# Cross-attention gating with top-k thresholds, followed by a routed mixture of experts

A Trainium2 kernel in raw Bass, and a series of changes to it. Each change is traced through the code, then its result is given.

For each of four batches the kernel forms similarity scores, searches a threshold per row, builds sigmoid gates in `A`, adds the gated result to a normalised `x` as `x1`, normalises that to `xn2` and routes every token to four of sixteen experts. Pool scatters token slots to `slot_d`, and the sync engine stores `xn2` to `xn_d` and the bias-corrected base rows to `acc_d`. The second half walks tiles of 128 slots: it gathers rows, multiplies them with weights split into high and low parts, scales the result and accumulates it into `acc_d`, which is copied to `out` at the end. `base_out` is the same buffer as `xn2`, and the PSUM banks are shared by several uses. Counted semaphores order the engines and the DMA transfers.

## The inputs

The reference program's inputs, by name, type and shape:

~~~text
x: float32 [4, 512, 512]
ctx_512: float32 [4, 512, 128]
L0_xattn_Wq: float32 [128, 128]
L0_xattn_Wk: float32 [128, 128]
L0_xattn_gamma_raw: float32 []
L0_ffn_router_weight: float32 [16, 512]
L0_ffn_router_bias: float32 [16]
L0_ffn_gate_up_proj: float32 [16, 512, 1024]
L0_ffn_gate_up_proj_bias: float32 [16, 1024]
L0_ffn_down_proj: float32 [16, 512, 512]
L0_ffn_down_proj_bias: float32 [16, 512]
~~~

## The kernel

This version passes the check below. Parts that the changes do not touch are left out, as marked.

~~~python
import concourse.bass as bass
from concourse import mybir
from contextlib import ExitStack
P = 128
NB, N, H = 4, 512, 512
C = 128
HEADS = 4
E, TOP_K, D = 16, 4, 512
RT = N // P
NT = NB * RT
TOKENS = NB * N
HC = H // P
KEEP = max(1, int(N * 0.3))
SIM_SCALE = 1.0 / ((C // HEADS) ** 0.5 * HEADS)
ALPHA, LIMIT = 1.702, 7.0
EPS = 1e-5
NEG = -3.0e38
GAINS = (0.8, 0.7, 0.6, 0.5, 0.4, 0.3)
QUANTILE, DENSITY = 0.54, 0.345
AIM = KEEP - 4.5
BIG = 2.0 ** 100
UNROLL = 4
FROZEN = UNROLL
EARLY = NB - 1
TILES = -(-(TOKENS * TOP_K // P + E - 1 + FROZEN) // UNROLL) * UNROLL
SLOTS = E * TOKENS
GU = 2 * D
WIDE = GU + H
TABLE = TILES + 4
LAPS = TILES // UNROLL
SURE = TOKENS * TOP_K // P // UNROLL - 1
FIELDS = {"expert": (0, 4, E - 1), "buffer": (0, 1, 1), "early_0": (4, 1, 1), "early_1": (5, 1, 1),
# ... lines 33 to 35 left out
HALF = HC // 2
BD_ROWS = 64 + E
RAW = (32 * HALF + 16, 32 * HALF)
def xattn_moe_kernel(nc, x, ctx_in, wq, wk, gamma_raw, rw, rb, gup, gupb, dwn, dwnb, out):
    f32r = mybir.dt.float32r
    fp32, u32, i32 = mybir.dt.float32, mybir.dt.uint32, mybir.dt.int32
    ALU = mybir.AluOpType
    ACT = mybir.ActivationFunctionType
    AX = mybir.AxisListType
    x_v = x.rearrange("b (r p) h -> p (b r) h", p=P)
    ctx_v = ctx_in.rearrange("b (r p) c -> p (b r) c", p=P)
    out_v = out.rearrange("b n h -> (b n) h")
    gup_v = gup.rearrange("e (c p) d -> e p c d", p=P)
    dwn_v = dwn.rearrange("e (c p) h -> e p c h", p=P)
    xn_d = nc.dram_tensor("xn_rows", [TOKENS + P, H], fp32, kind="Internal").ap()
    acc_d = nc.dram_tensor("acc_rows", [TOKENS + P, H], fp32, kind="Internal").ap()
    slot_d = nc.dram_tensor("slot_rows", [SLOTS + P, 2], u32, kind="Internal").ap()
    ctx = ExitStack()
    with ctx:
        def sb(name, shape, dt=fp32):
            return ctx.enter_context(nc.sbuf_tensor(name, shape, dt))
        def sem(name):
            return ctx.enter_context(nc.semaphore(name))
        banks = [ctx.enter_context(nc.psum_tensor(f"bank{i}", [P, 512], fp32)) for i in range(2)]
        bank67 = [ctx.enter_context(nc.psum_tensor(f"bank{i}", [P, 512], fp32)) for i in range(2, 4)]
        psG = [ctx.enter_context(nc.psum_tensor(f"gate_up_ps{i}", [P, GU], fp32)) for i in range(2)]
        ps_q, ps_k = banks
        ps_s = bank67
        ps_t = [psG[0][:, 0:512], psG[0][:, 512:1024]]
        ps_m = psG[1][:, 512:1024]
        ps_logit = ps_m[:, 0:RT * E]
        ps_rank = ps_m[:, 64:64 + RT * E]
        ps_rw = ps_m[:, 128:128 + HC * E]
        ps_cnt = ps_m[:, 192:192 + E]
        ps_ok = psG[1][:, 0:RT]
        ps_scT = [ps_t[0][0:BD_ROWS, :]] * EARLY + [bank67[1][0:BD_ROWS, :]]
        ps_bias = [[bank67[0][:], bank67[1][:], psG[1][:, 0:512], ps_m]] * EARLY + [
            [bank67[0][:], banks[1][:], bank67[1][:], ps_m]]
        ps_x, ps_h = banks
        ps_y = bank67
        raw_w = sb("raw_w", [P, HC, WIDE])
        bgu = sb("bgu", [P, 3, GU])
        gslot = sb("gslot", [P, UNROLL, 2], u32)
        aslot = sb("aslot", [P, UNROLL, 2], u32)
        ident = sb("ident", [P, P])
        tile_tab = sb("tile_tab", [1, 2, TABLE], i32)
        laps_tab = sb("laps_tab", [1, 1], i32)
        slot_i = sb("slot_i", [P, NT * TOP_K], u32)
        payload = sb("payload", [P, NT * TOP_K, 2], u32)
        at = -(-nc.sbuf_base // 64) * 64
        half_bytes = 2 * HC * WIDE * 4
        tile_bytes = 4 * (UNROLL * H + 4 * H + GU + 4 * D + 2 * D + 4 * D + 2 * H)
        area = sb("area", [P, (2 * half_bytes + tile_bytes) // 4 + 16])
        def placed(name, shape, offset, dt=fp32):
            n = 4
            for d in shape[1:]:
                n *= d
            free[0] = offset + n
            return nc.alloc_sbuf_tensor_at(name, shape, dt, offset=offset)
        free = [at]
        def tile_sb(name, shape, dt=fp32):
            return placed(name, shape, free[0], dt)
# ... lines 98 to 110 left out
        yb = tile_sb("yb", [P, 2, H])
        x_sb = placed("x_sb", [P, NT, H], at + half_bytes)
        ctxT, qT, kT = tile_sb("ctxT", [P, N]), tile_sb("qT", [P, N]), tile_sb("kT", [P, N])
        wq_sb, wk_sb = tile_sb("wq_sb", [P, C]), tile_sb("wk_sb", [P, C])
# ... lines 115 to 119 left out
        A = placed("A", [P, RT, N], xh_at)
# ... lines 121 to 175 left out
        onehot = sb("onehot", [P, RT, E])
        before = sb("before", [P, NT + 1, E])
        dense = sb("dense", [P, RT, E])
        dense_s = sb("dense_s", [P, RT, BD_ROWS])
        denseT = sb("denseT", [BD_ROWS, RT * P], f32r)
        pos = sb("pos", [P, RT, E])
        posk = sb("posk", [P, RT, TOP_K])
        base_out = xn2
        near = sb("near", [P, 5])
        turns = sb("turns", [P, 2, E])
# ... lines 186 to 193 left out
        S = {}
        for name in ("const_in", "ctx_in_s", "ctx_rest_in", "pad_out", "pool_c", "dve_c", "zeroed", "bd_in", "bd_high", "bd_split", "dense_high", "dense_split", "wT_ps", "wT_done", "gam_done",
                     "ctxT_ps", "ctxT_done", "q_ps", "k_ps", "qk_done", "s_ps", "s_done", "sig_done",
                     "a_done", "at_ps", "x1_done", "var1", "sd1", "aff1", "base_done", "var2", "sd2", "aff2",
                     "xn2_done", "xn2_out", "xt_ps", "xt_done", "logit_ps", "dl_done", "ex_done", "hot_done",
                     "rank_ps", "dense_done", "scT_ps", "scT_done", "bd_ps", "bo_done", "acc_out", "slots_done",
                     "payload_done", "scat", "chain", "words_done", "cnt_read", "table_in", "table_done", "guess_done", "counted", "moved", "ok_done", "ok_ps",
                     "raw_in0", "raw_in1", "hi_done", "lo_done", "xT_ps", "xh_done", "xl_done", "gu_ps", "gu_read", "gc_done", "sg_done",
                     "h_done", "hT_ps", "hh_done", "hl_done", "y_ps", "y_done", "added",
                     "gated", "fin", "all_added", "achain", "pchain", "turn"):
            S[name] = sem(name)
        x_in = [sem(f"x_in{b}") for b in range(NB)]
        gslot_in = [sem(f"gslot_in{k}") for k in range(UNROLL)]
        aslot_in = [sem(f"aslot_in{k}") for k in range(UNROLL)]
        gathered = [sem(f"gathered{k}") for k in range(UNROLL)]
        def known(T, below=1):
            return isinstance(T, int) and T < below
        def word(eng, row, T):
            if known(T, FROZEN) and row == 0:
                return 0
            cell = tile_tab[0:1, row, T:T + 1] if isinstance(T, int) else tile_tab[0:1, row, bass.ds(T, 1)]
            return eng.value_load(cell, min_val=0, max_val=(1 << 24) - 1)
        def field(eng, value, name):
            at_bit, bits, most = FIELDS[name]
            if isinstance(value, int):
                return (value >> at_bit) & ((1 << bits) - 1)
            return nc.s_assert_within(eng.snap((value >> at_bit) & ((1 << bits) - 1)), 0, most,
                                      skip_runtime_bounds_check_because="the table is built within these bounds")
        def final_lap(eng):
            return eng.value_load(laps_tab[0:1, 0:1], min_val=SURE, max_val=LAPS - 1)
        def slot_count(T, k):
            return 16 * ((T - k) // UNROLL + 1) if isinstance(T, int) else 4 * (T - k) + 16
        block = ctx.enter_context(nc.Block())
        @block.sync
        def _(sp):
# ... lines 229 to 233 left out
            sp.dma_start(gam[:, 0:1], gamma_raw.rearrange("(a e) -> a e", a=1).broadcast_to([P, 1])).then_inc(S["const_in"], 16)
            sp.dma_start(ctx_sb[:, RT:NT, :], ctx_v[:, RT:NT, :]).then_inc(S["ctx_rest_in"], 16)
            for b in range(NB):
                sp.dma_start(x_sb[:, b * RT:(b + 1) * RT, :], x_v[:, b * RT:(b + 1) * RT, :]).then_inc(x_in[b], 16)
            sp.wait_ge(S["zeroed"], 2)
            for row in (0, 32, 64):
                sp.dma_start(bd_raw[row:row + E, :], dwnb).then_inc(S["bd_in"], 16)
            sp.wait_ge(S["dve_c"], 3)
            sp.dma_start(slot_d.rearrange("(p a) t -> p a t", p=P), pad_rows.bitcast(u32)).then_inc(S["pad_out"], 16)
            sp.dma_start(xn_d[TOKENS:TOKENS + P, :], zero_rows).then_inc(S["pad_out"], 16)
            sp.dma_start(acc_d[TOKENS:TOKENS + P, :], zero_rows).then_inc(S["pad_out"], 16)
            sp.dma_start(xn_d[EARLY * N:TOKENS, :].rearrange("(r p) h -> p r h", p=P),
                         zero_rows.unsqueeze(1).broadcast_to([P, RT, H])).then_inc(S["pad_out"], 16)
            def load_half(e, h, bias_at, trio=0, j=0):
                gate_up, down, bias = (gup_v[e], dwn_v[e], gupb[e:e + 1, :]) if isinstance(e, int) else (
                    gup_v[bass.ds(e, 1)].rearrange("a p c d -> p (a c) d"),
                    dwn_v[bass.ds(e, 1)].rearrange("a p c d -> p (a c) d"), gupb[bass.ds(e, 1), :])
                done, at = S[f"raw_in{h}"], RAW[h] * (e if isinstance(e, int) else j)
                for c in range(HALF * h, HALF * (h + 1)):
                    if c % HALF:
                        if not isinstance(e, int):
                            sp.wait_ge(done, 3 * RAW[h] * trio + at)
                        elif e >= 2:
                            sp.wait_ge(done, at)
                    sp.dma_start(raw_w[:, c, 0:GU], gate_up[:, c, :]).then_inc(done, 16)
                    sp.dma_start(raw_w[:, c, GU:WIDE], down[:, c, :]).then_inc(done, 16)
                    at += 32
                    if c == 0:
                        sp.dma_start(bgu[:, bias_at, :], bias.broadcast_to([P, GU])).then_inc(done, 16)
                        at += 16
            load_half(0, 0, 0)
            load_half(0, 1, 0)
            for b in range(NB):
                rows = slice(b * N, (b + 1) * N)
                if b >= 2:
                    sp.wait_ge(S["lo_done"], HALF * (b - 1))
                    load_half(1, b - 2, 1)
                if b == EARLY:
                    sp.wait_ge(S["scat"], 16 * RT * TOP_K * EARLY)
                    for k in range(FROZEN):
                        sp.dma_start(gslot[:, k, :], slot_d[k * P:(k + 1) * P, :]).then_inc(gslot_in[k], 16)
                        sp.dma_start(aslot[:, k, :], slot_d[k * P:(k + 1) * P, :]).then_inc(aslot_in[k], 16)
                sp.wait_ge(S["xn2_done"], RT * (b + 1))
                sp.dma_start(xn_d[rows, :].rearrange("(r p) h -> p r h", p=P), xn2[:]).then_inc(S["xn2_out"], 16)
                sp.wait_ge(S["bo_done"], RT * (b + 1))
                sp.dma_start(acc_d[rows, :].rearrange("(r p) h -> p r h", p=P), base_out[:]).then_inc(S["acc_out"], 16)
            sp.wait_ge(S["words_done"], 1)
            for row in range(2):
                sp.dma_start(tile_tab[0:1, row, :], words[0:TABLE, row:row + 1]).then_inc(S["table_in"], 16)
            sp.wait_ge(S["table_in"], 32)
            sp.wait_ge(S["scat"], 16 * RT * TOP_K * NB)
            for T in range(1, UNROLL):
                k = (T + 3) % UNROLL
                sp.wait_ge(gathered[k], 16)
                tile = field(sp, word(sp, 1, T), "slots_3")
                sp.dma_start(gslot[:, k, :], slot_d[bass.ds(tile * P, P), :]).then_inc(gslot_in[k], 16)
            for e in range(2, min(4, E)):
                for h in range(2):
                    sp.wait_ge(S["lo_done"], HC * (e - 1) + HALF * (h + 1))
                    load_half(e, h, e % 3)
            with sp.Fori(1, (E - 1) // 3) as trio:
                for j in range(1, 4):
                    for h in range(2):
                        sp.wait_ge(S["lo_done"], HC * 3 * trio + (HC * (j - 1) + HALF * (h + 1)))
                        load_half(3 * trio + j, h, j % 3, trio, j)
            sp.wait_ge(S["all_added"], 1)
            sp.dma_start(out_v, acc_d[0:TOKENS, :]).then_inc(S["fin"], 16)
            sp.wait_ge(S["fin"], 16)
        @block.gpsimd
        def _(pool):
            c = S["pool_c"]
            pool.memset(ident[:], 0.0).then_inc(c, 1)
            pool.memset(lower[:], 1.0).then_inc(c, 1)
            pool.memset(ones[:], 1.0).then_inc(c, 1)
            pool.wait_ge(c, 3)
            pool.affine_select(out=ident[:], in_=ident[:], compare_op=ALU.not_equal, fill=1.0, base=0,
                               pattern=[[-1, P]], channel_multiplier=1).then_inc(c, 1)
# ... lines 311 to 313 left out
            pool.iota(iota_e[:], pattern=[[1, E]], base=0, channel_multiplier=0, **kw).then_inc(c, 1)
            pool.iota(slot0_e[:], pattern=[[TOKENS, E]], base=0, channel_multiplier=0, **kw).then_inc(c, 1)
            pool.iota(token_id[:], pattern=[[P, NT]], base=0, channel_multiplier=1).then_inc(c, 1)
            pool.iota(pad_i, pattern=[[1, (SLOTS + P) // P]], base=0, channel_multiplier=1).then_inc(c, 1)
            pool.iota(near[:], pattern=[[1, 5]], base=-1, channel_multiplier=1, **kw).then_inc(c, 1)
# ... lines 319 to 323 left out
            n = [0]
            def link(ins):
                n[0] += 1
                ins.then_inc(S["pchain"], 1)
                pool.wait_ge(S["pchain"], n[0])
            scattered = [0]
            def scatter(batches, count):
                for k in range(scattered[0], min(scattered[0] + count, batches * RT * TOP_K)):
                    if k == 0:
                        pool.wait_ge(S["pad_out"], 64)
                    if k % (RT * TOP_K) == 0:
                        pool.wait_ge(S["payload_done"], k // (RT * TOP_K) + 1)
                    pool.indirect_dma_start(slot_d, bass.IndirectOffsetOnAxis(slot_i[:, k:k + 1], 0),
                                            payload[:, k, :], None).then_inc(S["scat"], 16)
                    scattered[0] += 1
            pool.wait_ge(S["bd_in"], 48)
            pool.tensor_copy(bd_sb[:], bd_raw[:]).then_inc(S["bd_high"], 1)
            pool.wait_ge(S["bd_high"], 1)
            pool.tensor_tensor(bd_sb[32:32 + E, :], bd_raw[32:32 + E, :], bd_sb[32:32 + E, :].bitcast(fp32),
                               ALU.subtract).then_inc(S["bd_split"], 1)
            pool.wait_ge(S["bd_split"], 1)
            for b in range(NB):
                for it, gain in enumerate(GAINS):
                    for h in range(2):
# ... lines 348 to 354 left out
                if b >= 2:
                    scatter(b - 1, RT * TOP_K)
                pool.wait_ge(S[f"raw_in{b // HALF}"], RAW[b // HALF])
                pool.tensor_copy(w[:, 0, 0, b, :], raw_w[:, b, :]).then_inc(S["hi_done"], 1)
                pool.wait_ge(S["hi_done"], b + 1)
                pool.tensor_tensor(w[:, 0, 1, b, :], raw_w[:, b, :], w[:, 0, 0, b, :].bitcast(fp32),
                                   ALU.subtract).then_inc(S["lo_done"], 1)
            scatter(EARLY, NT * TOP_K)
            pool.wait_ge(S["xn2_out"], 16 * EARLY)
            pool.wait_ge(S["ctxT_ps"], NB)
            def gather(T, k):
                pool.wait_ge(gslot_in[k], slot_count(T, k))
                if not known(T, UNROLL):
                    pool.wait_ge(S["xT_ps"], T - UNROLL + 1)
                pool.sem_inc(S["turn"], 1)
                pool.indirect_dma_start(xg[:, k, :], None, xn_d,
                                        bass.IndirectOffsetOnAxis(gslot[:, k, 0:1], 0)).then_inc(gathered[k], 16)
            def add(T, k):
                pool.wait_ge(S["y_done"], T + 1)
                if not known(T):
                    pool.wait_ge(S["added"], 16 * T)
                pool.sem_inc(S["turn"], 1)
                pool.indirect_dma_start(acc_d, bass.IndirectOffsetOnAxis(aslot[:, k, 0:1], 0),
                                        yb[:, k % 2, :], None, compute_op=ALU.add).then_inc(S["added"], 16)
            def step(T, k):
                gather(T + 2, (k + 2) % UNROLL)
                if not known(T):
                    add(T - 1, (k - 1) % UNROLL)
            for T in range(FROZEN):
                gather(T, T)
            scatter(NB, NT * TOP_K)
            pool.wait_ge(S["xn2_out"], 16 * NB)
            pool.wait_ge(S["acc_out"], 16 * NB)
            for T in range(1, FROZEN):
                if T + 2 >= FROZEN:
# ... lines 390 to 401 left out
            for k in range(2):
                pool.wait_ge(gathered[k], 16 * final + 32)
            pool.wait_ge(aslot_in[0], 16 * final + 32)
            pool.wait_ge(gslot_in[2], 16 * final + 32)
            pool.sem_inc(S["turn"], 1)
        @block.scalar
        def _(act):
            n = [0]
            def link(ins):
                n[0] += 1
                ins.then_inc(S["achain"], 1)
                act.wait_ge(S["achain"], n[0])
            act.wait_ge(S["const_in"], 80)
            nc.scalar.activation(gam[:, 1:2], gam[:, 0:1], ACT.Sigmoid).then_inc(S["gam_done"], 1)
            def ctx_copy(b):
                act.wait_ge(S["ctxT_ps"], b + 1)
                if b:
                    act.wait_ge(S["k_ps"], b)
                nc.scalar.copy(ctxT[:], ps_q[:]).then_inc(S["ctxT_done"], 1)
            def qk_copy(b):
                if b:
                    act.wait_ge(S["s_ps"], RT * b)
                act.wait_ge(S["q_ps"], b + 1)
                nc.scalar.copy(qT[:], ps_q[:]).then_inc(S["qk_done"], 1)
                act.wait_ge(S["k_ps"], b + 1)
                nc.scalar.copy(kT[:], ps_k[:]).then_inc(S["qk_done"], 1)
            def scores(b):
                for r in range(RT):
                    i = RT * b + r
                    act.wait_ge(S["s_ps"], i + 1)
                    if b >= 2:
                        act.wait_ge(S["a_done"], RT * (b - 1))
                    nc.scalar.copy(sim[:, b % 2, r, :], ps_s[i % 2][:]).then_inc(S["s_done"], 1)
            def deviations(b):
                act.wait_ge(S["var1"], b + 1)
                nc.scalar.activation(sd1[:], mv1[:, :, :, 1], ACT.Sqrt, bias=eps_c[:]).then_inc(S["sd1"], 1)
            def search(b):
                act.wait_ge(S["guess_done"], b + 1)
                if b:
                    act.wait_ge(S["counted"], RT * len(GAINS) * b)
                for it in range(len(GAINS)):
                    beside_search(b, it)
                    for r in range(RT):
                        if it and r % 2 == 0:
                            act.wait_ge(S["moved"], 2 * (len(GAINS) * b + it - 1) + r // 2 + 1)
                        nc.scalar.activation(junk[:, r, :], sim[:, b % 2, r, :], ACT.Sign, bias=nguess[:, b % 2, r:r + 1],
                                             accum_out=signs[:, b % 2, r:r + 1]).then_inc(S["counted"], 1)
            def gates(b):
                if b:
                    act.wait_ge(S["x1_done"], RT * b)
                    act.wait_ge(S["at_ps"], RT * b)
                else:
                    act.wait_ge(S["pad_out"], 64)
                for r in range(RT):
                    nc.scalar.activation(A[:, r, :], sim[:, b % 2, r, :], ACT.Sigmoid, scale=SIM_SCALE).then_inc(S["sig_done"], 1)
                act.wait_ge(S["aff1"], b + 1)
                for r in range(RT):
                    nc.scalar.activation(x_sb[:, RT * b + r, :], x_sb[:, RT * b + r, :], ACT.Identity,
                                         bias=b1[:, b % 2, r:r + 1], scale=s1[:, b % 2, r:r + 1]).then_inc(S["base_done"], 1)
            def norm(b):
                act.wait_ge(S["var2"], b + 1)
                nc.scalar.activation(sd[:], mv[:, :, 1], ACT.Sqrt, bias=eps_c[:]).then_inc(S["sd2"], 1)
                act.wait_ge(S["aff2"], b + 1)
                if b:
                    act.wait_ge(S["acc_out"], 16 * b)
                    act.wait_ge(S["xt_ps"], RT * b)
                for r in range(RT):
# ... lines 469 to 475 left out
            def exponentials(b):
                act.wait_ge(S["dl_done"], b + 1)
                nc.scalar.activation(ex[:], dl[:], ACT.Sigmoid).then_inc(S["ex_done"], 1)
                nc.scalar.activation(ex_n[:], dl[:], ACT.Sigmoid, scale=-1.0).then_inc(S["ex_done"], 1)
            def routed(b):
                act.wait_ge(S["scT_ps"], b + 1)
                if b:
                    act.wait_ge(S["bd_ps"], RT * b)
                nc.scalar.copy(denseT[:], ps_scT[b]).then_inc(S["scT_done"], 1)
# ... lines 485 to 506 left out
            for b in range(NB):
# ... lines 508 to 517 left out
                if b == NB - 2:
                    exponentials(b)
                    routed(b)
            def load_slots(tile, k, buf, done):
                act.dma_start(buf[:, k, :], slot_d[bass.ds(tile * P, P), :]).then_inc(done[k], 16)
            def high_x(T, k):
                act.wait_ge(S["xT_ps"], T + 1)
                if not known(T, 2):
                    act.wait_ge(S["gu_ps"], T - 1)
                nc.scalar.copy(xh[:, k % 2, :], ps_x[:]).then_inc(S["xh_done"], 1)
            def high_h(T, k):
                act.wait_ge(S["hT_ps"], T + 1)
                if not known(T, 2):
                    act.wait_ge(S["y_ps"], T)
                nc.scalar.copy(hh[:, k % 2, :], ps_h[:]).then_inc(S["hh_done"], 1)
            def sigmoid(T, k):
                act.wait_ge(S["gc_done"], T + 1)
                if not known(T):
                    act.wait_ge(S["h_done"], T)
                nc.scalar.activation(sg[:], gc[:], ACT.Sigmoid, scale=ALPHA).then_inc(S["sg_done"], 1)
            def scale_y(T, k):
                act.wait_ge(aslot_in[k], slot_count(T, k))
                act.wait_ge(S["y_ps"], T + 2)
                if not known(T, 2):
                    act.wait_ge(S["added"], 16 * (T - 1))
                nc.scalar.mul(yb[:, k % 2, :], ps_y[k % 2][:],
                              aslot[:, k, 1:2].bitcast(fp32)).then_inc(S["y_done"], 1)
            def split_first(h):
                act.wait_ge(S[f"raw_in{h}"], 2 * RAW[h])
                for c in range(HALF * h, HALF * (h + 1)):
                    nc.scalar.copy(w[:, 1, 0, c, :], raw_w[:, c, :]).then_inc(S["hi_done"], 1)
            def split_high(own, when):
                for h in range(2):
                    with act.If(field(act, own, f"{when}_{h}")):
                        buf = 1 - field(act, own, "buffer")
                        act.wait_ge(S[f"raw_in{h}"], RAW[h] * field(act, own, "expert") + 2 * RAW[h])
                        act.wait_ge(S["y_ps"], field(act, own, "start") + 1)
                        for c in range(HALF * h, HALF * (h + 1)):
                            nc.scalar.copy(w[:, bass.ds(buf, 1), 0, c, :].rearrange("p a d -> p (a d)"),
                                           raw_w[:, c, :]).then_inc(S["hi_done"], 1)
# ... lines 558 to 596 left out
        def _(pe):
            T_ = nc.tensor.transpose
# ... lines 599 to 619 left out
            def scores(b):
                pe.wait_ge(S["qk_done"], 2 * b + 2)
                if b >= 3:
                    pe.wait_ge(S["bo_done"], RT * (b - 2))
                for r in range(RT):
                    i = RT * b + r
                    if i >= 2:
                        pe.wait_ge(S["s_done"], i - 1)
                    nc.tensor.matmul(ps_s[i % 2][:], qT[:, r * P:(r + 1) * P], kT[:], start=True, stop=True).then_inc(S["s_ps"], 1)
            def router_products(b, r):
                pe.wait_ge(S["xt_done"], RT * b + r + 1)
                for c in range(HC):
                    last = nc.tensor.matmul(ps_logit[:, r * E:(r + 1) * E], xn2T[:, r, c * P:(c + 1) * P],
                                            rwT[:, c * E:(c + 1) * E], start=(c == 0), stop=(c == HC - 1))
                return last
            def count_ok(b):
                pe.wait_ge(S["ok_done"], b + 1)
                nc.tensor.matmul(ps_ok, ones[:], okv[:], start=True, stop=True).then_inc(S["ok_ps"], 1)
            def rank(b):
                pe.wait_ge(S["hot_done"], b + 1)
                if b >= EARLY - 1:
                    nc.tensor.matmul(ps_cnt, ones[:], before[:, (b + 1) * RT, :], start=True, stop=True)
                nc.tensor.matmul(ps_rank, lower[:], onehot[:].rearrange("p r e -> p (r e)"), start=True, stop=False)
                nc.tensor.matmul(ps_rank, ones[:], before[:, b * RT:(b + 1) * RT, :].rearrange("p r e -> p (r e)"),
                                 start=False, stop=True).then_inc(S["rank_ps"], 1)
            def scores_across(b):
                pe.wait_ge(S["dense_split"], b + 1)
                if b == 0:
                    pe.wait_ge(S["bd_split"], 1)
                if b == EARLY:
                    pe.wait_ge(S["s_done"], NT)
                for r in range(RT):
                    last = T_(ps_scT[b][:, r * P:(r + 1) * P], dense_s[:, r, :], ident[:])
                last.then_inc(S["scT_ps"], 1)
            def bias_rows(b):
                pe.wait_ge(S["scT_done"], b + 1)
                pe.wait_ge(S["s_done"], RT * min(b + 3, NB))
                for r in range(RT):
                    if b == EARLY and r == RT - 1:
                        pe.wait_ge(S["cnt_read"], 1)
                    nc.tensor.matmul(ps_bias[b][r], denseT[:, r * P:(r + 1) * P], bd_sb[:], start=True, stop=True).then_inc(S["bd_ps"], 1)
            for b in range(2):
                project(b)
                scores(b)
            count_ok(0)
            for b in range(NB):
                if b + 2 < NB:
                    project(b + 2)
                pe.wait_ge(S["a_done"], RT * (b + 1))
                if b:
                    pe.wait_ge(S["scT_done"], b)
                for r in range(RT):
                    i = RT * b + r
                    if i >= 2:
                        pe.wait_ge(S["x1_done"], i - 1)
                    for j in range(RT):
                        last = T_(ps_t[r % 2][:, j * P:(j + 1) * P], A[:, j, r * P:(r + 1) * P], ident[:])
                    last.then_inc(S["at_ps"], 1)
                if b + 2 < NB:
                    scores(b + 2)
                pe.wait_ge(S["x1_done"], RT * (b + 1))
                if b:
                    pe.wait_ge(S["payload_done"], b)
                    pe.wait_ge(S["bo_done"], RT * b)
                for r in range(RT):
                    i = RT * b + r
                    pe.wait_ge(S["xn2_done"], i + 1)
                    if i >= 2:
                        pe.wait_ge(S["xt_done"], i - 1)
                    for c in range(HC):
                        last = T_(ps_t[r % 2][:, c * P:(c + 1) * P], xn2[:, r, c * P:(c + 1) * P], ident[:])
                    last.then_inc(S["xt_ps"], 1)
                    if r:
                        router_products(b, r - 1)
                router_products(b, RT - 1).then_inc(S["logit_ps"], 1)
                if b + 1 < NB:
                    count_ok(b + 1)
                if b < EARLY:
                    rank(b)
                    scores_across(b)
                    bias_rows(b)
            pe.sem_inc(S["y_ps"], 1)
            def tr_x(T, k):
                pe.wait_ge(gathered[k], slot_count(T, k))
                if not known(T):
                    pe.wait_ge(S["xl_done"], T)
                for c in range(HC):
                    last = T_(ps_x[:, c * P:(c + 1) * P], xg[:, k, c * P:(c + 1) * P], ident[:])
                last.then_inc(S["xT_ps"], 1)
            def tr_h(T, k):
                pe.wait_ge(S["h_done"], T + 1)
                if not known(T):
                    pe.wait_ge(S["hl_done"], T)
                for c in range(HC):
                    last = T_(ps_h[:, c * P:(c + 1) * P], hb[:, k % 2, c * P:(c + 1) * P], ident[:])
                last.then_inc(S["hT_ps"], 1)
            def product(out_ps, high, low, buf, cols):
                n_mm = 3 * HC
                m = 0
                for c in range(HC):
                    rows = slice(c * P, (c + 1) * P)
                    for lhs, part in ((high, 0), (high, 1), (low, 0)):
                        last = nc.tensor.matmul(out_ps, lhs[:, rows],
                                                w[:, bass.ds(buf, 1), part, c, cols].rearrange("p a d -> p (a d)"),
                                                start=(m == 0), stop=(m == n_mm - 1))
                        m += 1
                return last
            def gate_up(T, k, half, buf):
                cols = slice(half * 512, (half + 1) * 512)
                last = product(psG[k % 2][:, cols], xh[:, k % 2, :], xl[:, k % 2, :], buf, cols)
                if half:
                    last.then_inc(S["gu_ps"], 1)
            def down(T, k, buf):
                pe.wait_ge(S["hl_done"], T + 1)
                if not known(T, 2):
                    pe.wait_ge(S["y_done"], T - 1)
                product(ps_y[k % 2][:], hh[:, k % 2, :], hl[:, k % 2, :], buf, slice(GU, WIDE)).then_inc(S["y_ps"], 1)
            def step(T, k):
                own = word(pe, 0, T)
                buf, need = field(pe, own, "buffer"), HC * field(pe, own, "expert") + HC
                pe.wait_ge(S["lo_done"], need)
                pe.wait_ge(S["xl_done"], T + 1)
                if not known(T, 2):
# ... lines 743 to 751 left out
                if known(T, 2) and T == 1:
                    pe.wait_ge(S["bo_done"], NT)
                gate_up(T, k, 1, buf)
                if not known(T):
# ... lines 756 to 773 left out
        def _(dve):
            n = [0]
            V = nc.vector
            def link(ins):
                n[0] += 1
                ins.then_inc(S["chain"], 1)
                dve.wait_ge(S["chain"], n[0])
            def send(ins):
                n[0] += 1
                ins.then_inc(S["chain"], 1)
            def join():
                dve.wait_ge(S["chain"], n[0])
# ... lines 786 to 793 left out
            V.memset(eps_c[:], EPS).then_inc(S["dve_c"], 1)
            V.tensor_scalar(pad_rows[:, :, 0], pad_i, P - 1, TOKENS, ALU.bitwise_and, ALU.bitwise_or).then_inc(S["dve_c"], 1)
            V.memset(before[:, 0, :], 0.0).then_inc(S["dve_c"], 1)
            V.tensor_copy(payload[:, :, 0].rearrange("p (i k) -> p i k", k=TOP_K),
                          token_id[:].bitcast(u32).unsqueeze(2).broadcast_to([P, NT, TOP_K])).then_inc(S["dve_c"], 1)
            dve.wait_ge(S["wT_ps"], 1)
            V.tensor_copy(wqT[:], ps_k[:, 0:P]).then_inc(S["wT_done"], 1)
# ... lines 801 to 805 left out
            def x_statistics(b):
                dve.wait_ge(x_in[b], 16)
                for r in range(RT):
                    send(V.bn_stats(st1[:, 1, r, :], x_sb[:, b * RT + r, :]))
            def sim_statistics(b):
                for r in range(RT):
                    dve.wait_ge(S["s_done"], RT * b + r + 1)
                    send(V.bn_stats(st1[:, 0, r, :], sim[:, b % 2, r, :]))
                join()
                for w in range(2):
                    for r in range(RT):
                        ins = V.bn_aggr(mv1[:, w, r, :], st1[:, w, r, :])
                        if w == 0 or r < RT - 1:
                            send(ins)
                join()
                ins.then_inc(S["var1"], 1)
            def first_guess(b):
                dve.wait_ge(S["sd1"], b + 1)
                send(V.tensor_scalar(slope[:, b % 2, :], sd1[:, 0, :], 1.0 / (N * DENSITY), None, ALU.mult))
                V.scalar_tensor_tensor(out=nguess[:, b % 2, :], in0=sd1[:, 0, :], scalar=-QUANTILE, in1=mv1[:, 0, :, 0],
                                       op0=ALU.mult, op1=ALU.subtract).then_inc(S["guess_done"], 1)
                link(V.reciprocal(rs[:], sd1[:, 1, :]))
                link(V.tensor_scalar(rs[:], rs[:], gam[:, 3:4], None, ALU.mult))
                link(V.scalar_tensor_tensor(out=b1[:, b % 2, :], in0=mv1[:, 1, :, 0], scalar=-1.0, in1=rs[:],
                                            op0=ALU.mult, op1=ALU.mult))
                V.tensor_scalar(s1[:, b % 2, :], rs[:], 1.0, None, ALU.add).then_inc(S["aff1"], 1)
            def thresholds(b):
                dve.wait_ge(S["moved"], 2 * len(GAINS) * (b + 1))
# ... lines 834 to 870 left out
            def add_bias(b, r):
                dve.wait_ge(S["xn2_out"], 16 * b + 16)
                dve.wait_ge(S["bd_ps"], RT * b + r + 1)
                V.tensor_tensor(base_out[:, r, :], ps_bias[b][r], x1[:, r, :], ALU.add).then_inc(S["bo_done"], 1)
            def low_x(T, k):
                dve.wait_ge(S["xh_done"], T + 1)
                V.tensor_tensor(xl[:, k % 2, :], ps_x[:], xh[:, k % 2, :].bitcast(fp32),
                                ALU.subtract).then_inc(S["xl_done"], 1)
            def low_h(T, k):
                dve.wait_ge(S["hh_done"], T + 1)
                V.tensor_tensor(hl[:, k % 2, :], ps_h[:], hh[:, k % 2, :].bitcast(fp32),
                                ALU.subtract).then_inc(S["hl_done"], 1)
            def gate(T, k, bias):
# ... lines 884 to 887 left out
                gv = gu[:].rearrange("p (d t) -> p t d", t=2)
                V.tensor_scalar(gc[:], gv[:, 0, :], LIMIT, None, ALU.min).then_inc(S["gc_done"], 1)
                V.tensor_scalar(uc[:], gv[:, 1, :], LIMIT, -LIMIT, ALU.min, ALU.max).then_inc(S["gated"], 1)
                dve.wait_ge(S["gated"], 2 * T + 1)
                dve.wait_ge(S["gc_done"], T + 1)
# ... lines 893 to 899 left out
            def split_first(h):
                for c in range(HALF * h, HALF * (h + 1)):
                    dve.wait_ge(S["hi_done"], HC + c + 1)
                    V.tensor_tensor(w[:, 1, 1, c, :], raw_w[:, c, :], w[:, 1, 0, c, :].bitcast(fp32),
                                    ALU.subtract).then_inc(S["lo_done"], 1)
            def split_low(own):
                for h in range(2):
                    early, late = FIELDS[f"early_{h}"][0], FIELDS[f"late_{h}"][0]
                    with dve.If(dve.snap(((own >> early) & 1) + ((own >> late) & 1))):
                        buf = dve.snap(1 - field(dve, own, "buffer"), min_val=0, max_val=1)
                        need = HC * field(dve, own, "expert") + HC
                        for c in range(HALF * h, HALF * (h + 1)):
                            dve.wait_ge(S["hi_done"], need + (c + 1))
                            V.tensor_tensor(w[:, bass.ds(buf, 1), 1, c, :].rearrange("p a d -> p (a d)"), raw_w[:, c, :],
                                            w[:, bass.ds(buf, 1), 0, c, :].rearrange("p a d -> p (a d)").bitcast(fp32),
                                            ALU.subtract).then_inc(S["lo_done"], 1)
            def step(T, k):
                own = word(dve, 0, T)
                if not known(T):
                    low_h(T - 1, (k - 1) % UNROLL)
                low_x(T + 1, (k + 1) % UNROLL)
                gate(T, k, field(dve, own, "bias"))
                if not known(T, FROZEN):
                    split_low(own)
                elif T >= FROZEN - 2:
                    split_first(T - (FROZEN - 2))
# ... lines 926 to 934 left out
            for r in range(RT):
                dve.wait_ge(S["s_ps"], RT + r + 1)
                V.tensor_copy(sim[:, 1, r, :], ps_s[r % 2][:]).then_inc(S["s_done"], 1)
            x_statistics(1)
            sim_statistics(1)
            first_guess(1)
            thresholds(0)
            for b in range(NB):
# ... lines 943 to 950 left out
                                                in1=x_sb[:, RT * b + r, :], op0=ALU.mult, op1=ALU.add))
                join()
                if b:
                    for r in range(RT):
                        add_bias(b - 1, r)
                if b + 2 < NB:
                    x_statistics(b + 2)
                if b:
                    dve.wait_ge(S["xn2_done"], RT * b)
                    dve.wait_ge(S["bo_done"], RT * b)
                for r in range(RT):
                    dve.wait_ge(S["at_ps"], RT * b + r + 1)
                    V.scalar_tensor_tensor(out=x1[:, r, :], in0=ps_t[r % 2], scalar=gam[:, 2:3],
                                           in1=x_sb[:, RT * b + r, :], op0=ALU.mult, op1=ALU.add).then_inc(S["x1_done"], 1)
                dve.wait_ge(S["x1_done"], RT * (b + 1))
                for r in range(RT):
                    send(V.bn_stats(st[:, r, :], x1[:, r, :]))
                join()
                for r in range(RT):
# ... lines 970 to 976 left out
                link(V.tensor_tensor(b2[:], mv[:, :, 0], r2[:], ALU.mult))
                V.tensor_scalar(b2[:], b2[:], -1.0, None, ALU.mult).then_inc(S["aff2"], 1)
                if b + 2 < NB:
                    sim_statistics(b + 2)
                if b + 1 < NB:
                    thresholds(b + 1)
                if b + 2 < NB:
                    first_guess(b + 2)
                dve.wait_ge(S["logit_ps"], b + 1)
# ... lines 986 to 1029 left out
                if b == EARLY - 1:
                    link(V.tensor_scalar(short[:], ps_cnt[:, 0:1], -1.0, float(FROZEN * P), ALU.mult, ALU.add))
                    link(V.tensor_scalar(short[:], short[:], 0.0, None, ALU.max))
                V.tensor_copy(payload[:, sl, 1].bitcast(fp32), score[:].rearrange("p r k -> p (r k)")).then_inc(S["payload_done"], 1)
                if b == 0:
                    dve.wait_ge(S["zeroed"], 2)
# ... lines 1036 to 1039 left out
                if b == EARLY - 1:
                    send(V.tensor_tensor(slot0_e[:, 0:1], slot0_e[:, 0:1], short[:], ALU.add))
                    link(V.tensor_tensor(fill[:, 0:1], fill[:, 0:1], short[:], ALU.add))
            dve.wait_ge(S["rank_ps"], NB)
            V.tensor_tensor(til_i[:], ps_cnt, fill[:], ALU.add).then_inc(S["cnt_read"], 1)
            dve.wait_ge(S["cnt_read"], 1)
# ... lines 1046 to 1061 left out
            def table_words():
# ... lines 1063 to 1084 left out
                V.scalar_tensor_tensor(out=words[:, 0:1], in0=splits, scalar=float(1 << FIELDS["early_0"][0]),
                                       in1=flag[:, 0:1], op0=ALU.mult, op1=ALU.add).then_inc(S["words_done"], 1)
                V.tensor_scalar(laps_tab[:], total_i[0:1, :], 2, None, ALU.arith_shift_right).then_inc(S["table_done"], 1)
            table_words()
            step(1, 1)
# ... lines 1090 to 1100 left out
_INS = ["x", "ctx_512", "L0_xattn_Wq", "L0_xattn_Wk", "L0_xattn_gamma_raw", "L0_ffn_router_weight",
        "L0_ffn_router_bias", "L0_ffn_gate_up_proj", "L0_ffn_gate_up_proj_bias", "L0_ffn_down_proj",
        "L0_ffn_down_proj_bias"]
_OUTS = [((4, 512, 512), "float32")]
def kernel(**inputs):
# ... lines 1106 to 1111 left out
    for name in _INS:
        a = _np.ascontiguousarray(_np.atleast_1d(_np.asarray(inputs[name])))
        arrays[f"in_{name}_dram"] = a
        args.append(nc.dram_tensor(f"in_{name}_dram", a.shape, _mybir.dt.from_np(a.dtype), kind="ExternalInput").ap())
    for i, (shape, dtype) in enumerate(_OUTS):
        dt = _mybir.dt.from_np(_np.dtype(dtype))
        args.append(nc.dram_tensor(f"out_{i}_dram", shape, dt, kind="ExternalOutput").ap())
# ... lines 1119 to 1122 left out
~~~

## The check

Each version is built for the chip and then run in the instruction-level simulator with its race detector on. The run must end, and the outputs must be finite and agree with the reference within bounds. A version can fail by a data race (a PSUM bank conflict among them), a semaphore race, a deadlock, NaN or inf, wrong values, a read of memory that it has not written, or a refusal by the build. The simulator fills memory that was never written with NaN and refuses most reads of bytes that still belong to an earlier tile.

## Change 1, to the kernel above

~~~diff
--- before.py
+++ after.py
@@ -330,7 +330,7 @@
             def scatter(batches, count):
                 for k in range(scattered[0], min(scattered[0] + count, batches * RT * TOP_K)):
                     if k == 0:
-                        pool.wait_ge(S["pad_out"], 64)
+                        pool.wait_ge(S["pad_out"], 48)
                     if k % (RT * TOP_K) == 0:
                         pool.wait_ge(S["payload_done"], k // (RT * TOP_K) + 1)
                     pool.indirect_dma_start(slot_d, bass.IndirectOffsetOnAxis(slot_i[:, k:k + 1], 0),
@@ -451,7 +451,7 @@
                     act.wait_ge(S["x1_done"], RT * b)
                     act.wait_ge(S["at_ps"], RT * b)
                 else:
-                    act.wait_ge(S["pad_out"], 64)
+                    act.wait_ge(S["pad_out"], 48)
                 for r in range(RT):
                     nc.scalar.activation(A[:, r, :], sim[:, b % 2, r, :], ACT.Sigmoid, scale=SIM_SCALE).then_inc(S["sig_done"], 1)
                 act.wait_ge(S["aff1"], b + 1)
~~~

The waits on `pad_out` in `scatter` and in the first call of `gates` now ask for 48 instead of 64, while four transfers still increment it. Two things are to be checked: whether the padding of `slot_d` has landed before the first indirect write to it, and whether every transfer counted by `pad_out` has finished reading its source before `gates` writes `A`.

The sync engine issues four transfers that count on `pad_out`: the padding of `slot_d`, the spare rows of `xn_d`, those of `acc_d`, and the zeros for the last batch of `xn_d`. Each adds 16, 64 in all, and no wait stands between them. The DMA page of the Trainium skill says that each participating engine posts its own +1, so with several transfers in flight a lower count does not tell which have landed. In `scatter`, 48 may therefore be made up without all of the `slot_d` padding.

In `gates(0)` the wait is the `else` branch in front of the first write of `A`. The first three transfers can make up 48, and so can the last three, or twelve engines that have finished all four. Nothing holds the fourth transfer's increments back until after this wait, so one source may still be read while `A` is written. The lines that place these sources are left out.

Both waits have the fault. The one in `gates` belongs to batch 0, while Pool's printed loop first calls `scatter` in its third pass, so Activation meets the semaphore race first.

Verdict: it fails with a semaphore race.

Result: the version failed with a semaphore race.

~~~text
SemaphoreRace: Activation (I-1868) waits for semaphore $103 pad_out >= 48, which can be met by SP (I-97) (incremented it to 16), SP (I-98) (incremented it to 32), SP (I-99) (incremented it to 48) and also by SP (I-98) (incremented it to 32), SP (I-99) (incremented it to 48), SP (I-100) (incremented it to 64): on hardware the wait may pass after either.
~~~

## Change 2, to the kernel above

~~~diff
--- before.py
+++ after.py
@@ -680,7 +680,6 @@
                 pe.wait_ge(S["x1_done"], RT * (b + 1))
                 if b:
                     pe.wait_ge(S["payload_done"], b)
-                    pe.wait_ge(S["bo_done"], RT * b)
                 for r in range(RT):
                     i = RT * b + r
                     pe.wait_ge(S["xn2_done"], i + 1)
@@ -957,7 +956,6 @@
                     x_statistics(b + 2)
                 if b:
                     dve.wait_ge(S["xn2_done"], RT * b)
-                    dve.wait_ge(S["bo_done"], RT * b)
                 for r in range(RT):
                     dve.wait_ge(S["at_ps"], RT * b + r + 1)
                     V.scalar_tensor_tensor(out=x1[:, r, :], in0=ps_t[r % 2], scalar=gam[:, 2:3],
~~~

The change removes two waits on `bo_done`: the tensor engine's before the transposes of `xn2`, and the vector engine's before the writes of `x1`. Two things are to be checked: whether `add_bias` has read `ps_m` before `router_products` writes `ps_logit` for the next batch, and whether `add_bias` has finished reading `x1` before the next batch's values overwrite it.

For an early batch, `ps_bias[b][3]` is `ps_m`, and `ps_logit` lies in it. The sync engine stores `base_out` only after `bo_done` reaches `RT * (b + 1)`, and `norm(b)` waits for `acc_out` at `16 * b`. The tensor engine's `pe.wait_ge(S["xn2_done"], i + 1)` precedes `router_products(b, ...)`, so the chain `bo_done`, `acc_out`, `xn2_done` puts the read of `ps_m` first. That place holds.

In the vector engine's pass b = 1, `add_bias(0, r)` reads `x1[:, r, :]`, and the later loop writes the same rows. Between them it waits on `x_in[3]`, on `xn2_done` for 4 and on `at_ps` for 5. The 4 comes from `norm(0)`, which needs no `add_bias`. Before `at_ps` the tensor engine's printed waits in pass 1 are `a_done`, `scT_done` and `x1_done`; none is `bo_done`. So no semaphore orders the read of `x1` by `add_bias(0, 0)` before the write: a data race.

The PSUM page of the Trainium skill calls the Vector queue strict FIFO, and seven instructions lie between. A chip would have finished the read; the detector wants a semaphore.

Verdict: it fails with a data race.

Result: the version failed with a data race.

~~~text
RaceCondition: Single-core race (core 0)
WRITE(x1) without proper synchronization with prior op READ(x1) which is DVE instruction #196, but this WRITE is only synchronized with DVE instructions through #195.
Prior Instruction I-30220 : DVE TensorTensor wait:S[bd_ps]>=1 out=[dt.float32@xn2_set:[[2048, 128], [1, 512]]] in=[dt.float32@bank2_set:[[512, 128], [1, 512]], dt.float32@x1_set:[[2048, 128], [1, 512]]] op=AluOpType.add  update:S[bo_done]++1
[cut]
~~~

## Change 3, to the kernel above

~~~diff
--- before.py
+++ after.py
@@ -957,7 +957,6 @@
                     x_statistics(b + 2)
                 if b:
                     dve.wait_ge(S["xn2_done"], RT * b)
-                    dve.wait_ge(S["bo_done"], RT * b)
                 for r in range(RT):
                     dve.wait_ge(S["at_ps"], RT * b + r + 1)
                     V.scalar_tensor_tensor(out=x1[:, r, :], in0=ps_t[r % 2], scalar=gam[:, 2:3],
~~~

The vector engine no longer waits for `bo_done` before it writes a batch's `x1`; the tensor engine keeps its own wait on that semaphore. Two things are to be checked: whether the reads of `x1` by `add_bias` for the previous batch are ordered before these writes, and whether the remaining waits keep the banks of `ps_bias` intact until `add_bias` has read them.

`add_bias(0, r)` reads `x1[:, r, :]` in the vector engine's pass b = 1, after a `join()`. The loop that follows writes `x1` behind `xn2_done` for 4 and `at_ps` for 5. `xn2_done` at 4 belongs to batch 0's `norm`, which needs no `add_bias`. The tensor engine raises `at_ps` to 5 in its own pass 1, before `scores(3)` waits for `bo_done` at 4 and before the kept `pe.wait_ge(S["bo_done"], RT * b)`. Both waits stand behind the increment that the vector engine takes, so they order nothing for it. The read of `x1` by `add_bias(0, 0)` and the first write of batch 1 are unordered: a data race. The Vector queue is in order and seven instructions lie between, so a chip would not be harmed.

The banks stay intact. `scores(3)` waits for `bo_done` at 4 before it writes `bank67`. `count_ok(b + 1)` and `router_products`, which write `psG[1]`, follow the kept wait for `RT * b` in the same pass, and so does the next `bias_rows`. Only `x1` is unprotected.

Verdict: it fails with a data race.

Result: the version failed with a data race.

~~~text
RaceCondition: Single-core race (core 0)
WRITE(x1) without proper synchronization with prior op READ(x1) which is DVE instruction #196, but this WRITE is only synchronized with DVE instructions through #195.
Prior Instruction I-30223 : DVE TensorTensor wait:S[bd_ps]>=1 out=[dt.float32@xn2_set:[[2048, 128], [1, 512]]] in=[dt.float32@bank2_set:[[512, 128], [1, 512]], dt.float32@x1_set:[[2048, 128], [1, 512]]] op=AluOpType.add  update:S[bo_done]++1
[cut]
~~~

## Change 4, to the kernel above

~~~diff
--- before.py
+++ after.py
@@ -62,15 +62,15 @@
         ps_q, ps_k = banks
         ps_s = bank67
         ps_t = [psG[0][:, 0:512], psG[0][:, 512:1024]]
+        ps_bd = [psG[1][:, 0:512], psG[0][:, 512:1024]]
         ps_m = psG[1][:, 512:1024]
         ps_logit = ps_m[:, 0:RT * E]
         ps_rank = ps_m[:, 64:64 + RT * E]
         ps_rw = ps_m[:, 128:128 + HC * E]
         ps_cnt = ps_m[:, 192:192 + E]
-        ps_ok = psG[1][:, 0:RT]
+        ps_ok = ps_bd[0][:, 0:RT]
         ps_scT = [ps_t[0][0:BD_ROWS, :]] * EARLY + [bank67[1][0:BD_ROWS, :]]
-        ps_bias = [[bank67[0][:], bank67[1][:], psG[1][:, 0:512], ps_m]] * EARLY + [
-            [bank67[0][:], banks[1][:], bank67[1][:], ps_m]]
+        ps_bias = [[ps_bd[r % 2] for r in range(RT)]] * EARLY + [[bank67[0][:], banks[1][:], bank67[1][:], ps_m]]
         ps_x, ps_h = banks
         ps_y = bank67
         raw_w = sb("raw_w", [P, HC, WIDE])
@@ -634,6 +634,8 @@
                 return last
             def count_ok(b):
                 pe.wait_ge(S["ok_done"], b + 1)
+                if b >= 2:
+                    pe.wait_ge(S["bo_done"], RT * (b - 1))
                 nc.tensor.matmul(ps_ok, ones[:], okv[:], start=True, stop=True).then_inc(S["ok_ps"], 1)
             def rank(b):
                 pe.wait_ge(S["hot_done"], b + 1)
@@ -653,8 +655,10 @@
                 last.then_inc(S["scT_ps"], 1)
             def bias_rows(b):
                 pe.wait_ge(S["scT_done"], b + 1)
-                pe.wait_ge(S["s_done"], RT * min(b + 3, NB))
-                for r in range(RT):
+                for r in range(RT):
+                    i = RT * b + r
+                    if i >= 2 and b < EARLY:
+                        pe.wait_ge(S["bo_done"], i - 1)
                     if b == EARLY and r == RT - 1:
                         pe.wait_ge(S["cnt_read"], 1)
                     nc.tensor.matmul(ps_bias[b][r], denseT[:, r * P:(r + 1) * P], bd_sb[:], start=True, stop=True).then_inc(S["bd_ps"], 1)
@@ -668,6 +672,8 @@
                 pe.wait_ge(S["a_done"], RT * (b + 1))
                 if b:
                     pe.wait_ge(S["scT_done"], b)
+                if b:
+                    pe.wait_ge(S["bo_done"], RT * b)
                 for r in range(RT):
                     i = RT * b + r
                     if i >= 2:
@@ -680,7 +686,6 @@
                 pe.wait_ge(S["x1_done"], RT * (b + 1))
                 if b:
                     pe.wait_ge(S["payload_done"], b)
-                    pe.wait_ge(S["bo_done"], RT * b)
                 for r in range(RT):
                     i = RT * b + r
                     pe.wait_ge(S["xn2_done"], i + 1)
@@ -957,7 +962,6 @@
                     x_statistics(b + 2)
                 if b:
                     dve.wait_ge(S["xn2_done"], RT * b)
-                    dve.wait_ge(S["bo_done"], RT * b)
                 for r in range(RT):
                     dve.wait_ge(S["at_ps"], RT * b + r + 1)
                     V.scalar_tensor_tensor(out=x1[:, r, :], in0=ps_t[r % 2], scalar=gam[:, 2:3],
~~~

Early batches' bias products now alternate between two halves of `psG`, and waits on `bo_done` and `s_done` are added, moved or removed to match. Two things are to be checked: whether `psG[0][:, 512:1024]`, shared with `ps_t[1]`, is never overwritten before its reader finishes, and whether each `bo_done` wait on the tensor engine can be met by an `add_bias` that needs nothing issued after it.

`ps_bd[1]` and `ps_t[1]` are both `psG[0][:, 512:1024]`. In an early pass b it takes transposes of `A`, transposes of `xn2`, then bias rows 1 and 3. `x1_done` at `RT * (b + 1)` separates the first two. `router_products(b, 3)` waits for `xt_done` at 4b + 4 before row 1. Row 3 waits for `bo_done` at 4b + 2, which counts `add_bias(b, 1)`. Pass b + 1 waits for `RT * (b + 1)` before its transposes, and its `at_ps` carries that to the vector engine's writes of `x1`. Rows 0 and 2 take the half that holds `ps_ok`, as row 2 did before; `hot_done`, `dense_split` and `scT_done` still stand between `count_ok(b + 1)` and row 0. Early bias rows leave `bank67` and `ps_m`, so the dropped `s_done` guards nothing there; `scores_across(EARLY)` still waits for `NT`.

Row 2 waits for 4b + 1, which `add_bias(b, 0)` gives from row 0's `bd_ps` and the `xn2` store's `xn2_out`; row 3 needs row 1 alike. The vector engine calls them in pass b + 1 before that pass's `at_ps`, and `logit_ps`, waited for in pass b, is issued before `bias_rows(b)`. The waits at the pass start, in `count_ok` and in `scores(3)` name rows of earlier passes, so no circle closes.

Verdict: it passes the check.

Result: the version passed the check.
